# A change to a kernel

A Trainium2 kernel in raw Bass. Each change is traced through the code before it is run; then its result is given, and at the end why.

## The inputs

From the reference program:

~~~python
kernel_name = 'mk_seq_postln_d1_jaxref_r4_920df3'
_drawn_inputs = setup_inputs
def setup_inputs(seed: int=0):
    np.random.seed(seed)
    _w = jnp.asarray
    def _L0_attn_setup():
        import jax, jax.numpy as jnp
        import numpy as np
        B, T, C, H = (2, 512, 256, 16)
        HS = C // H
        def _rope_cos_sin(t, hs):
            pos = jnp.arange(t, dtype=jnp.float32)[:, None]
            i = jnp.arange(1, hs // 2 + 1, dtype=jnp.float32)[None]
            theta = 1.0 / 10000.0 ** (2.0 * (i - 1.0) / hs)
            ang = pos * theta
            return (jnp.cos(ang), jnp.sin(ang))
        def _apply_rope(u, cos, sin):
            u2 = u.reshape(*u.shape[:-1], HS // 2, 2)
            x0, x1 = (u2[..., 0], u2[..., 1])
            c = cos[None, None]
            s = sin[None, None]
            r0 = x0 * c - x1 * s
            r1 = x0 * s + x1 * c
            return jnp.stack([r0, r1], axis=-1).reshape(u.shape)
        key = jax.random.key(seed)
        ks = jax.random.split(key, 5)
        return {'x': jax.random.normal(ks[0], (B, T, C), dtype=jnp.float32), 'W_qkv': jax.random.normal(ks[1], (C, 3 * C), dtype=jnp.float32) * 0.02, 'b_qkv': jax.random.normal(ks[2], (3 * C,), dtype=jnp.float32) * 0.02, 'W_proj': jax.random.normal(ks[3], (C, C), dtype=jnp.float32) * 0.02, 'b_proj': jax.random.normal(ks[4], (C,), dtype=jnp.float32) * 0.02}
    _L0_attn_in = _L0_attn_setup()
    def _L0_ffn_setup():
        import jax, jax.numpy as jnp
        import numpy as np
        B, S, D = (4, 512, 256)
        E = 8
        DFF = 1024
        CAP_FACTOR = 1.25
        key = jax.random.key(seed)
        ks = jax.random.split(key, 4)
        std_gate = float(np.sqrt(0.1 / D))
        inputs = jax.random.normal(ks[0], (B, S, D), dtype=jnp.float32)
        gate_w = jax.random.normal(ks[1], (E, D), dtype=jnp.float32) * std_gate
        w1 = jax.random.normal(ks[2], (E, D, DFF), dtype=jnp.float32) * (1.0 / np.sqrt(D))
        b1 = jnp.zeros((E, DFF), dtype=jnp.float32)
        w2 = jax.random.normal(ks[3], (E, DFF, D), dtype=jnp.float32) * (1.0 / np.sqrt(DFF))
        b2 = jnp.zeros((E, D), dtype=jnp.float32)
        return {'inputs': inputs, 'gate_w': gate_w, 'w1': w1, 'b1': b1, 'w2': w2, 'b2': b2}
    _L0_ffn_in = _L0_ffn_setup()
    _d = {'L0_attn_x': _L0_attn_in['x'], 'L0_attn_W_qkv': _L0_attn_in['W_qkv'], 'L0_attn_b_qkv': _L0_attn_in['b_qkv'], 'L0_attn_W_proj': _L0_attn_in['W_proj'], 'L0_attn_b_proj': _L0_attn_in['b_proj'], 'L0_ffn_gate_w': _L0_ffn_in['gate_w'], 'L0_ffn_w1': _L0_ffn_in['w1'], 'L0_ffn_b1': _L0_ffn_in['b1'], 'L0_ffn_w2': _L0_ffn_in['w2'], 'L0_ffn_b2': _L0_ffn_in['b2']}
    _x0 = _d['L0_attn_x']
    _d['L0_attn_x'] = jax.random.normal(jax.random.fold_in(jax.random.key(seed), 1), (2, 2048, 256), dtype=_x0.dtype)
    del _x0
    return _d
def setup_inputs(seed=0):
    import zlib
    import numpy as np
    out = dict(_drawn_inputs(seed))
    spreads = {'L0_ffn_b1': (0.0, 0.569), 'L0_ffn_b2': (0.0, 0.406)}
    factors = {'L0_attn_W_qkv': 6.14, 'L0_attn_b_qkv': 4.281, 'L0_attn_W_proj': 3.342}
    for name, (base, spread) in spreads.items():
        noise = np.random.default_rng([zlib.crc32(name.encode()), seed]).standard_normal(out[name].shape)
        drawn = base * np.exp(spread * noise) if base else spread * noise
        out[name] = jnp.asarray(drawn.astype(out[name].dtype))
    for name, factor in factors.items():
        out[name] = (out[name] * factor).astype(out[name].dtype)
    return out
~~~

## The kernel

This version passes the check below. Parts that the changes do not touch are left out, as marked.

~~~python
import math
from contextlib import ExitStack
import numpy as np
import concourse.bass as bass
from concourse import mybir
F32 = mybir.dt.float32
BF16 = mybir.dt.bfloat16
F32R = mybir.dt.float32r
U32 = mybir.dt.uint32
ALU = mybir.AluOpType
ACT = mybir.ActivationFunctionType
AX = mybir.AxisListType
P = 128
B, T, C, H = 2, 2048, 256, 16
HS = C // H
KT = C // P
E, DFF = 8, 1024
CAP = math.ceil(1.25 * B * T / E)
CHUNK = 512
NCH = T // CHUNK
TPC = CHUNK // P
QKG = 2 * C // P
SCALE = 1.0 / math.sqrt(HS)
EPS = 1e-5
TERMS = [(0, 0), (0, 1), (1, 0), (1, 1), (0, 2), (2, 0)]
NTERM = len(TERMS)
SROWS = NTERM * HS
NPIECE = 3
KROWS = SROWS + NPIECE
HPU = 4
NG = H // HPU
UNITS = B * NG
VW = 2 * HS
LOWEST = -3.0e38
def in_register(engine, value):
    return value if isinstance(value, int) else engine.to_reg(value)
def project_qkv(nc, x, wqk, wv, bqk, bv2, rope_cos, rope_sin, ident, no_rows, pieces_d, v_d, slots_d):
    with ExitStack() as ctx:
        def sb(name, shape, dt=F32):
            return ctx.enter_context(nc.sbuf_tensor(name, shape, dt))
        def ps(name, shape, dt=F32):
            return ctx.enter_context(nc.psum_tensor(name, shape, dt))
        def sem(name):
            return ctx.enter_context(nc.semaphore(name))
# ... lines 45 to 90 left out
        def _(sp):
            for semaphore in primed:
                sp.sem_inc(semaphore, 1)
            def load_x(b, c):
                k = 2 * b + c // 2
                sp.wait_ge(x_turned[c % 2], 1 + k)
                sp.dma_start(xin[c % 2][:], x[b, c]).then_inc(x_loaded[c % 2], 16)
            def store(b, c):
                done = (NCH * b + c + 1)
                cols = slice(c * CHUNK, (c + 1) * CHUNK)
                sp.wait_ge(v_ready, 1 + 2 * done)
                sp.dma_start(v_d[b, c], vt[c % 2][:].rearrange("p t h w -> p t (h w)")).then_inc(v_stored[c % 2], 16)
                for n, (ready, piece) in enumerate(((hi_ready, hi), (mid_ready, mid), (low_ready, low))):
                    sp.wait_ge(ready, QKG * done)
                    sp.dma_start(pieces_d[b, n, :, :, cols], piece[c % 2][:]).then_inc(pieces_stored[c % 2], 16)
            sp.dma_start(id_s[:], ident).then_inc(id_loaded, 16)
            sp.dma_start(xin[0][:], x[0, 0]).then_inc(x_loaded[0], 16)
            sp.dma_start(wqk_s[:], wqk).then_inc(wqk_loaded, 16)
            sp.dma_start(bqk_s[:], bqk).then_inc(wqk_loaded, 16)
            for part, cols in enumerate((slice(0, CHUNK), slice(CHUNK, T))):
                sp.dma_start(cos_s[:, cols], rope_cos[:, cols]).then_inc(rope_loaded[part], 16)
                sp.dma_start(sin_s[:, cols], rope_sin[:, cols]).then_inc(rope_loaded[part], 16)
                if part == 0:
                    sp.dma_start(wv_s[:], wv).then_inc(wv_loaded, 16)
                    sp.dma_start(bv_s[:], bv2).then_inc(wv_loaded, 16)
                    sp.dma_start(xin[1][:], x[0, 1]).then_inc(x_loaded[1], 16)
            with sp.Fori(0, B - 1) as b:
                for c in range(NCH):
                    if c + 2 < NCH:
                        load_x(b, c + 2)
                    else:
                        load_x(b + 1, c + 2 - NCH)
                    store(b, c)
            sp.dma_start(slots_d, no_rows).then_inc(slots_filled, 16)
            for c in range(NCH):
                if c + 2 < NCH:
                    load_x(B - 1, c + 2)
                store(B - 1, c)
            sp.wait_ge(slots_filled, 16)
            for i in range(2):
                sp.wait_ge(pieces_stored[i], 1 + 16 * NPIECE * B * NCH // 2)
                sp.wait_ge(v_stored[i], 1 + 16 * B * NCH // 2)
        @block.tensor
        def _(pe):
            pe.wait_ge(id_loaded, 16)
            def turn(b, c):
                i, n = c % 2, NCH * b + c
                pe.wait_ge(x_loaded[i], 16 * (2 * b + c // 2 + 1))
                pe.wait_ge(xT_ready, 1 + KT * n)
                for kt in range(KT):
                    for t in range(TPC):
                        last = nc.tensor.transpose(psT[:, kt, t * P:(t + 1) * P],
                                                   xin[i][:, t, kt * P:(kt + 1) * P], id_s[:])
                last.then_inc(x_turned[i], 1)
            def project_qk(b, c):
                i, n = c % 2, NCH * b + c
                pe.wait_ge(xT_ready, 1 + KT * (n + 1))
                pe.wait_ge(raw_ready, 1 + QKG * n)
                for g in range(QKG):
                    for kt in range(KT):
                        last = nc.tensor.matmul(psP[:, g, :], wqk_s[:, kt, g * P:(g + 1) * P], xT[i][:, kt, :],
                                                start=(kt == 0), stop=(kt == KT - 1))
                    last.then_inc(qk_projected, 1)
            def project_v(b, c):
                i, n = c % 2, NCH * b + c
                pe.wait_ge(v_ready, 1 + 2 * n)
                for t in range(TPC):
                    for kt in range(KT):
                        last = nc.tensor.matmul(psV[:, t, :], xT[i][:, kt, t * P:(t + 1) * P], wv_s[:, kt, :],
                                                start=(kt == 0), stop=(kt == KT - 1))
                    if t % 2:
                        last.then_inc(v_projected, 1)
            def batch(b, last_one):
                for c in range(NCH):
                    project_qk(b, c)
                    if c + 1 < NCH:
                        turn(b, c + 1)
                    elif not last_one:
                        turn(b + 1, 0)
                    project_v(b, c)
            turn(0, 0)
            pe.wait_ge(wqk_loaded, 32)
            pe.wait_ge(wv_loaded, 32)
            with pe.Fori(0, B - 1) as b:
                batch(b, False)
            batch(B - 1, True)
        @block.scalar
        def _(act):
            def turn(b, c):
                i = c % 2
                act.wait_ge(x_turned[i], 1 + 2 * b + c // 2 + 1)
                for kt in range(KT):
                    nc.scalar.activation(xT[i][:, kt, :], psT[:, kt, :], ACT.Copy).then_inc(xT_ready, 1)
            def evacuate(b, c, g):
                i, n = c % 2, NCH * b + c
                act.wait_ge(qk_projected, QKG * n + g + 1)
                nc.scalar.activation(raw[i][:, g, :], psP[:, g, :], ACT.Identity,
                                     bias=bqk_s[:, g:g + 1]).then_inc(raw_ready, 1)
            def cut_hi(b, c, g):
                i, n = c % 2, NCH * b + c
                if g == 0:
                    act.wait_ge(pieces_stored[i], 1 + 16 * NPIECE * (2 * b + c // 2))
                act.wait_ge(roped, QKG * n + g + 1)
                nc.scalar.activation(hi[i][:, g, :], raw[i][:, g, :], ACT.Copy).then_inc(hi_ready, 1)
            def cut_mid(b, c, g):
                i, n = c % 2, NCH * b + c
                act.wait_ge(rest_ready, QKG * n + g + 1)
                nc.scalar.activation(mid[i][:, g, :], rots[i][:, g, :], ACT.Copy).then_inc(mid_ready, 1)
            def batch(b, last_one):
                for c in range(NCH):
                    evacuate(b, c, 0)
                    for g in range(QKG):
                        if g + 1 < QKG:
                            evacuate(b, c, g + 1)
                        elif c + 1 < NCH:
                            turn(b, c + 1)
                        elif not last_one:
                            turn(b + 1, 0)
                        cut_hi(b, c, g)
                        if g:
                            cut_mid(b, c, g - 1)
                    cut_mid(b, c, QKG - 1)
            turn(0, 0)
            act.wait_ge(wqk_loaded, 32)
            with act.Fori(0, B - 1) as b:
                batch(b, False)
            batch(B - 1, True)
        @block.vector
        def _(dve):
            for i in range(2):
                nc.vector.memset(vt[i][:], 1.0).then_inc(ones_set, 1)
            dve.wait_ge(ones_set, 2)
            dve.wait_ge(wv_loaded, 32)
            swap = [r ^ 1 for r in range(32)]
            def rope(b, c, g):
                i, n, cols = c % 2, NCH * b + c, slice(c * CHUNK, (c + 1) * CHUNK)
                done = QKG * n + g + 1
                raws = in_register(dve, 1 + done)
                dve.wait_ge(rope_loaded[min(c, 1)], 32)
                dve.wait_ge(raw_ready, raws)
                nc.vector.stream_shuffle(rot[i][:, g, :], raw[i][:, g, :], mask=swap).then_inc(rotated, 1)
                if g:
                    rest(b, c, g - 1)
                dve.wait_ge(rotated, done)
                nc.vector.tensor_tensor(rots[i][:, g, :], rot[i][:, g, :], sin_s[:, cols],
                                        ALU.mult).then_inc(rot_scaled, 1)
                dve.wait_ge(cos_scaled, done)
                dve.wait_ge(rot_scaled, done)
                nc.vector.tensor_tensor(raw[i][:, g, :], xcos[i][:, g, :], rots[i][:, g, :],
                                        ALU.add).then_inc(roped, 1)
            def rest(b, c, g):
                i, done = c % 2, QKG * (NCH * b + c) + g + 1
                dve.wait_ge(hi_ready, done)
                dve.wait_ge(roped, done)
                nc.vector.tensor_tensor(rots[i][:, g, :], raw[i][:, g, :], hi[i][:, g, :],
                                        ALU.subtract).then_inc(rest_ready, 1)
            with dve.Fori(0, B) as b:
                for c in range(NCH):
                    for g in range(QKG):
                        rope(b, c, g)
                    dve.wait_ge(v_stored[c % 2], 1 + 16 * (2 * b + c // 2))
                    for half in range(2):
                        dve.wait_ge(v_projected, 2 * (NCH * b + c) + half + 1)
                        tiles = slice(2 * half, 2 * half + 2)
                        nc.vector.tensor_tensor(vt[c % 2][:, tiles, :, 0:HS],
                                                psV[:, tiles, :].rearrange("p t (h d) -> p t h d", d=HS),
                                                bv_s[:].rearrange("p t (h d) -> p t h d", d=HS),
                                                ALU.add).then_inc(v_ready, 1)
                        if half == 0:
                            rest(b, c, QKG - 1)
        @block.gpsimd
        def _(pool):
            def scale_cos(b, c, g):
                i, n, cols = c % 2, NCH * b + c, slice(c * CHUNK, (c + 1) * CHUNK)
                done = in_register(pool, 1 + QKG * n + g + 1)
                pool.wait_ge(rope_loaded[min(c, 1)], 32)
                pool.wait_ge(raw_ready, done)
                nc.gpsimd.tensor_tensor(xcos[i][:, g, :], raw[i][:, g, :], cos_s[:, cols],
                                        ALU.mult).then_inc(cos_scaled, 1)
            def cut_low(b, c, g):
                i, n = c % 2, NCH * b + c
                pool.wait_ge(mid_ready, QKG * n + g + 1)
                nc.gpsimd.tensor_tensor(low[i][:, g, :], rots[i][:, g, :], mid[i][:, g, :],
                                        ALU.subtract).then_inc(low_ready, 1)
            with pool.Fori(0, B) as b:
                for c in range(NCH):
                    pool.wait_ge(pieces_stored[c % 2], 1 + 16 * NPIECE * (2 * b + c // 2))
                    for g in range(QKG):
                        scale_cos(b, c, g)
                        if g >= 2:
                            cut_low(b, c, g - 2)
                    for g in range(QKG - 2, QKG):
                        cut_low(b, c, g)
ORDER = range(NCH - 1, -1, -1)
STEPS = [(c, kb, max(0, kb * P - c * CHUNK)) for c in ORDER for kb in range(TPC * (c + 1))]
NSTEP = len(STEPS)
LAST = [max(n for n, s in enumerate(STEPS) if s[0] == c) for c in range(NCH)]
DIAG = [n for n, (c, kb, _) in enumerate(STEPS) if kb >= TPC * c]
NQT = T // P
MAXJOBS = [(i, t, j, min(CHUNK, (i + 1) * P - t * CHUNK), t == i // TPC)
           for t in ORDER for i in range(TPC * t, NQT) for j in range(HPU)]
NMAX = len(MAXJOBS)
TURNED = (slice(0, 2), slice(2, 4))
NRING = NMAX + 2
assert NRING % 3 == 0 and NSTEP % 2 == 0
EARLY, FIRST_MAX, END_MAX, TURN_AT = 20, 1, 33, 35
EARLY_EACH = 4
# ... lines 298 to 310 left out
PLAN = max_plan()
EARLY_PLAN = {n: range(min(EARLY, EARLY_EACH * k), min(EARLY, EARLY_EACH * (k + 1)))
              for k, n in enumerate(range(TURN_AT, NSTEP))}
EARLY_REST = range(min(EARLY, EARLY_EACH * (NSTEP - TURN_AT)), EARLY)
def attention(nc, pieces_d, v_d, causal, ident16, o_d):
    with ExitStack() as ctx:
        def sb(name, shape, dt=F32):
            return ctx.enter_context(nc.sbuf_tensor(name, shape, dt))
        def sem(name):
            return ctx.enter_context(nc.semaphore(name))
# ... lines 321 to 333 left out
        scores = [ctx.enter_context(nc.psum_tensor(f"scores{p}", [P, 2, CHUNK], F32)) for p in range(2)]
        ring = [ctx.enter_context(nc.psum_tensor(f"ring{i}", [P, CHUNK], F32)) for i in range(3)]
        out_p = ctx.enter_context(nc.psum_tensor("out_p", [P, CHUNK], F32))
# ... lines 337 to 352 left out
        N_FOLD = 4
# ... lines 354 to 356 left out
        def _(sp):
            for semaphore in primed:
                sp.sem_inc(semaphore, 1)
            def load_chunk(b, g, i, c):
                cols = slice(c * CHUNK, (c + 1) * CHUNK)
                for r, (qp, kp) in enumerate(TERMS):
                    rows = slice(r * HS, (r + 1) * HS)
                    for stack, side, piece in ((q_stack, 0, qp), (k_stack, 1, kp)):
                        sp.dma_start(stack[i][rows, :, cols],
                                     pieces_d[b, piece, side, g, :, :, cols]).then_inc(stack_loaded[i][c], 16)
            def load_v(b, g, i):
                sp.dma_start(v_s[i][:], v_d[b, :, :, :, g]).then_inc(v_loaded[i], 16)
            def load_max(i):
                for pc in range(NPIECE):
                    at = (pc % 2) * HPU * NQT
                    sp.dma_start(q_stack[i][SROWS + pc:SROWS + pc + 1],
                                 max_rows[at:at + HPU * NQT, pc // 2, :]).then_inc(max_loaded[i], 16)
            def store_o(u, b, g, c):
                copied = in_register(sp, 1 + NCH * u + NCH - c)
                sp.wait_ge(const_loaded, 32)
                sp.wait_ge(o_copied, copied)
                sp.dma_start(o_d[NCH * b + c, g], o_s[c % 2][:]).then_inc(o_stored[c % 2], 16)
# ... lines 379 to 409 left out
        def _(pe):
# ... lines 411 to 436 left out
            def max_job(u, i, m):
                qt, t, j, w, _ = MAXJOBS[m]
                if not (isinstance(u, int) and u == 0 and m < 3):
                    pe.wait_ge(ring_read, NRING * u + m - 2)
                nc.tensor.matmul(ring[m % 3][:, 0:w], q_stack[i][0:SROWS, j, qt * P:(qt + 1) * P],
                                 k_stack[i][0:SROWS, j, t * CHUNK:t * CHUNK + w],
                                 start=True, stop=True).then_inc(ring_full, 1)
            def wait_chunk(i, m, uses):
                qt, t, j, _, _ = MAXJOBS[m]
                if (qt, j) == (TPC * t, 0):
                    pe.wait_ge(stack_loaded[i][t], 16 * 2 * NTERM * uses)
# ... lines 448 to 455 left out
            def maxima(u, i, uses, jobs):
                for m in jobs:
                    wait_chunk(i, m, uses)
                    max_job(u, i, m)
# ... lines 460 to 492 left out
        def _(act):
            def exp_step(u, n):
                off = STEPS[n][2]
                for p in range(2):
                    act.wait_ge(scores_ready[p], NSTEP * u + n + 1)
                    if p == 0:
                        act.wait_ge(pv_done[n % 2], 1 + (NSTEP // 2) * u + n // 2)
                    nc.scalar.activation(probs[n % 2][:, 2 * p:2 * p + 2, off:CHUNK], scores[p][:, :, off:CHUNK],
                                         ACT.Exp, scale=SCALE).then_inc(exp_done[p], 1)
            def copy_o(u, c):
                n = LAST[c]
                act.wait_ge(pv_done[n % 2], 1 + (NSTEP // 2) * u + n // 2 + 1)
                act.wait_ge(o_stored[c % 2], 1 + 16 * (2 * u + (NCH - 1 - c) // 2))
                nc.scalar.activation(o_s[c % 2][:], out_p[:], ACT.Copy).then_inc(o_copied, 1)
            def unit(u, ahead):
                for n in range(1, NSTEP):
                    exp_step(u, n)
                    for c in ORDER:
                        if n - 1 == LAST[c]:
                            copy_o(u, c)
                if ahead:
                    exp_step(u + 1, 0)
                copy_o(u, 0)
            exp_step(0, 0)
            with act.Fori(0, UNITS - 1) as u:
                unit(u, True)
            unit(UNITS - 1, False)
        @block.vector
        def _(dve):
            nc.vector.memset(part_max[:], LOWEST).then_inc(maxima_set, 1)
            nc.vector.memset(max_pieces[:], 0.0).then_inc(maxima_set, 1)
            dve.wait_ge(maxima_set, 2)
            dve.wait_ge(const_loaded, 32)
            def read_max(u, m):
                qt, t, j, w, diag = MAXJOBS[m]
                out = part_max[:, qt, j, t:t + 1]
                if diag:
                    full = in_register(dve, NRING * u + m + 1)
                    read = in_register(dve, NRING * u + m - 3)
                    dve.wait_ge(const_loaded, 32)
                    dve.wait_ge(ring_full, full)
                    if not (isinstance(u, int) and u == 0 and m < 4):
                        dve.wait_ge(ring_read, read)
                    nc.vector.tensor_tensor_reduce(out=scratch[:, j, 0:w], in0=ring[m % 3][:, 0:w],
                                                   in1=mask_s[:, CHUNK - w:CHUNK], scale=1.0, scalar=LOWEST,
                                                   op0=ALU.add, op1=ALU.max, accum_out=out).then_inc(ring_read, 1)
                else:
                    dve.wait_ge(ring_full, NRING * u + m + 1)
                    nc.vector.tensor_reduce(out, ring[m % 3][:, 0:w], axis=AX.X, op=ALU.max).then_inc(ring_read, 1)
            def fold_maxima(u):
                dve.wait_ge(ring_read, NRING * u + NMAX)
                nc.vector.tensor_reduce(row_max[:].rearrange("p j i -> p i j"), part_max[:], axis=AX.X,
                                        op=ALU.max).then_inc(fold, 1)
                dve.wait_ge(fold, N_FOLD * u + 1)
                nc.vector.tensor_scalar(max_pieces[:, 0], row_max[:], -1.0, None, ALU.mult).then_inc(fold, 1)
                dve.wait_ge(fold, N_FOLD * u + 2)
                nc.vector.scalar_tensor_tensor(max_rest[:], row_max[:], -1.0, max_pieces[:, 0],
                                               ALU.mult, ALU.subtract).then_inc(fold, 1)
                dve.wait_ge(fold, N_FOLD * u + 3)
                nc.vector.tensor_copy(max_pieces[:, 1], max_rest[:]).then_inc(fold, 1)
                dve.wait_ge(fold, N_FOLD * u + 4)
                nc.vector.tensor_tensor(max_pieces[:, 2], max_rest[:], max_pieces[:, 1],
                                        ALU.subtract).then_inc(pieces_ready, 1)
                for s in range(2):
                    m = NMAX + s
                    dve.wait_ge(ring_full, NRING * u + m + 1)
                    nc.vector.tensor_copy(max_rows[:, s, :],
                                          ring[m % 3][:, 0:P // 2].bitcast(BF16)).then_inc(ring_read, 1)
            for m in range(NMAX):
                read_max(0, m)
            fold_maxima(0)
            with dve.Fori(1, UNITS) as u:
                for m in range(NMAX):
                    read_max(u, m)
                fold_maxima(u)
        @block.gpsimd
        def _(pool):
            for i in range(2):
                nc.gpsimd.memset(k_stack[i][SROWS:KROWS], 1.0).then_inc(ones_set, 1)
            with pool.Fori(0, UNITS) as u:
                for d, n in enumerate(DIAG):
                    off = STEPS[n][2]
                    done = in_register(pool, NSTEP * u + n + 1)
                    pool.wait_ge(const_loaded, 32)
                    for p in range(2):
                        pool.wait_ge(exp_done[p], done)
                    block_ = probs[n % 2][:, :, off:off + P]
                    nc.gpsimd.affine_select(out=block_, in_=block_, compare_op=ALU.is_ge, fill=0.0, base=0,
                                            pattern=[[0, HPU], [1, P]], channel_multiplier=-1).then_inc(masked, 1)
RW = C + 4
PROB, TOKEN = C, C + 1
NOWHERE = 1.0e6
TILES = B * T // P
NBLK = CAP // P
FT = DFF // P
assert CAP == NBLK * P
def project_and_gate(nc, x, o_d, wproj, bproj, gate, ident, before, ones, prefer, slot_base, tok0, slots_d, out_d,
                     w_whole, w_first):
    with ExitStack() as ctx:
        def sb(name, shape, dt=F32):
            return ctx.enter_context(nc.sbuf_tensor(name, shape, dt))
        def ps(name, shape, dt=F32):
            return ctx.enter_context(nc.psum_tensor(name, shape, dt))
        def sem(name):
            return ctx.enter_context(nc.semaphore(name))
# ... lines 598 to 684 left out
        N_GATE = 15
# ... lines 686 to 688 left out
        def _(sp):
            for semaphore in primed:
                sp.sem_inc(semaphore, 1)
            def load(n, i):
                sp.dma_start(o_s[i][:], o_d[n]).then_inc(loaded[i], 16)
                sp.dma_start(x_s[i][:], x[n]).then_inc(loaded[i], 16)
            def load_two_ahead(n, i):
                turned, summed = in_register(sp, TPC * (n + 1)), in_register(sp, n + 1)
                sp.wait_ge(w_loaded, 16 * (n_w - 1))
                sp.wait_ge(o_turned, turned)
                sp.wait_ge(xb_ready, summed)
                load(n + 2, i)
            def store(n, i):
                done = in_register(sp, 1 + TPC * (n + 1))
                sp.wait_ge(w_loaded, 16 * (n_w - 1))
                sp.wait_ge(plain_ready, done)
                sp.dma_start(out_d[n], plain[i][:]).then_inc(plain_stored[i], 16)
            load(0, 0)
            for dst, src in ((id_s, ident), (bproj_s, bproj), (wproj_s, wproj), (gate_s, gate), (before_s, before),
                             (ones_s, ones), (prefer_s, prefer), (slot_base_s, slot_base), (token_s, tok0)):
                sp.dma_start(dst[:], src).then_inc(w_loaded, 16)
            load(1, 1)
            load_two_ahead(0, 0)
            with sp.Fori(0, NC3 // 2 - 2) as k:
                for i in (1, 0):
                    n = 2 * k + 2 - i
                    load_two_ahead(n, i)
                    store(n - 1, 1 - i)
            load_two_ahead(NC3 - 3, 1)
            for dst, src in zip(w_whole, w_first):
                sp.dma_start(dst[:], src).then_inc(w_first_loaded, 16)
            for n in range(NC3 - 4, NC3):
                store(n, n % 2)
            for i in range(2):
                sp.wait_ge(plain_stored[i], 1 + 16 * NC3 // 2)
            sp.wait_ge(w_first_loaded, 32)
# ... lines 725 to 753 left out
            def turn_x1(n, i):
                pe.wait_ge(rows_ready, TPC * (n + 1))
                for kt in range(KT):
                    for t in range(TPC):
                        last = nc.tensor.transpose(psD[:, kt, t * P:(t + 1) * P],
                                                   rows[i][:, t, kt * P:(kt + 1) * P], id_s[:])
                last.then_inc(x1_turned, 1)
# ... lines 761 to 814 left out
        def _(act):
            act.wait_ge(w_loaded, 16 * (n_w - 1))
            act.wait_ge(set_up, 2)
            def copy_yT(n, t):
                act.wait_ge(y_turned, TPC * n + t + 1)
                nc.scalar.activation(yT[t % 2][:], psB[:], ACT.Copy).then_inc(yT_ready, 1)
            def deviations(n, i):
                act.wait_ge(mv_ready, TPC * (n + 1))
                nc.scalar.activation(std[i][:], mv[i][:, :, 1], ACT.Sqrt, bias=eps_s[:]).then_inc(std_ready, 1)
                act.wait_ge(var_step, 2 * (n + 1))
                nc.scalar.activation(std2[i][:], var2[i][:], ACT.Sqrt, bias=eps_s[:]).then_inc(std2_ready, 1)
            def copy_x1T(n):
                act.wait_ge(x1_turned, n + 1)
                for kt in range(KT):
                    nc.scalar.activation(x1T[:, kt, :], psD[:, kt, :], ACT.Copy).then_inc(x1T_ready, 1)
            def exponentials(n):
                act.wait_ge(shifted_ready, n + 1)
                nc.scalar.activation(expd[:], shifted[:], ACT.Exp).then_inc(exp_ready, 1)
            def plain_rows(n, i, h, tiles):
                if tiles[0] == 0:
                    act.wait_ge(rstd2_ready, n + 1)
                    act.wait_ge(plain_stored[i], 1 + 16 * h)
                for t in tiles:
                    nc.scalar.activation(plain[i][:, t, :], rows[i][:, t, 0:C], ACT.Copy,
                                         scale=rstd2[i][:, t:t + 1]).then_inc(plain_ready, 1)
            def both(n, i, h_before):
                copy_yT(n, 0)
                plain_rows(n - 1, 1 - i, h_before, (0, 1))
                copy_yT(n, 1)
                plain_rows(n - 1, 1 - i, h_before, (2, 3))
                copy_yT(n, 2)
                copy_x1T(n - 1)
                copy_yT(n, 3)
                exponentials(n - 1)
                deviations(n, i)
            for t in range(TPC):
                copy_yT(0, t)
            deviations(0, 0)
            with act.Fori(0, NC3 // 2 - 1) as k:
                both(2 * k + 1, 1, k)
                both(2 * k + 2, 0, k)
            both(NC3 - 1, 1, NC3 // 2 - 1)
            copy_x1T(NC3 - 1)
            plain_rows(NC3 - 1, 1, NC3 // 2 - 1, range(TPC))
            exponentials(NC3 - 1)
        @block.vector
        def _(dve):
# ... lines 862 to 876 left out
            def residual(n, i, t):
# ... lines 878 to 886 left out
                dve.wait_ge(set_up, 4)
                dve.wait_ge(stat_ready, done)
                nc.vector.bn_aggr(mv[i][:, t, :], stats[t % 2][:]).then_inc(mv_ready, 1)
            def norm_chunk(n, i, h):
# ... lines 891 to 900 left out
                for t in range(TPC):
                    nc.vector.tensor_scalar(rows[i][:, t, 0:C], res[i][:, t, :], mv[i][:, t, 0:1],
                                            rstd[i][:, t:t + 1], ALU.subtract, ALU.mult).then_inc(rows_ready, 1)
            def norm_plain(n, i):
                dve.wait_ge(std2_ready, n + 1)
                nc.vector.reciprocal(rstd2[i][:], std2[i][:]).then_inc(rstd2_ready, 1)
            def step(n, k, instruction):
                instruction.then_inc(gate_step, 1)
            def wait_step(n, k):
                dve.wait_ge(gate_step, N_GATE * n + k)
            def per_tile(ap):
                return ap.unsqueeze(2).to_broadcast([P, TPC, E])
            def choose(n):
                dve.wait_ge(logits_ready, n + 1)
                step(n, 1, nc.vector.tensor_reduce(top[:], logits, axis=AX.X, op=ALU.max))
                wait_step(n, 1)
                nc.vector.tensor_tensor(shifted[:], logits, per_tile(top[:]), ALU.subtract).then_inc(shifted_ready, 1)
                dve.wait_ge(shifted_ready, n + 1)
                step(n, 2, nc.vector.scalar_tensor_tensor(wanted[:], shifted[:], 0.0, prefer_s[:],
# ... lines 920 to 924 left out
            def place(n, i):
# ... lines 926 to 947 left out
                nc.vector.tensor_tensor(slot[i][:], slot1[:], dropped[:], ALU.add).then_inc(slots_ready, 1)
            def both(n, i, h, last=False):
                norm_plain(n - 1, 1 - i)
                normalise(n, 2)
# ... lines 952 to 978 left out
        @block.gpsimd
        def _(pool):
            for i in range(2):
                nc.gpsimd.dma_start(primer[i:i + 1, :], ident[i:i + 1, :]).then_inc(rows_sent[i], 16)
            pool.wait_ge(w_loaded, 16 * (n_w - 1))
            def add_bias(n, i, h):
                pool.wait_ge(loaded[i], 32 * (h + 1))
                if not (isinstance(n, int) and n == 0):
                    pool.wait_ge(res_ready, 1 + TPC * (n - 1))
                nc.gpsimd.tensor_tensor(xb[i][:], x_s[i][:], bproj_s[:].unsqueeze(1).to_broadcast([P, TPC, C]),
                                        ALU.add).then_inc(xb_ready, 1)
            def send(n, i):
                done = in_register(pool, 1 + (n + 1))
                pool.wait_ge(w_loaded, 16 * (n_w - 1))
                pool.wait_ge(slots_ready, done)
                for t in range(TPC):
                    nc.gpsimd.indirect_dma_start(
                        slots_d, bass.IndirectOffsetOnAxis(ap=slot[i][:, t:t + 1], axis=0),
                        rows[i][:, t, :], None, bounds_check=E * CAP - 1, oob_is_err=False,
                    ).then_inc(rows_sent[i], 16)
            add_bias(0, 0, 0)
            add_bias(1, 1, 0)
            with pool.Fori(0, NC3 // 2 - 1) as k:
                add_bias(2 * k + 2, 0, k + 1)
                send(2 * k, 0)
                add_bias(2 * k + 3, 1, k + 1)
                send(2 * k + 1, 1)
            for n in (NC3 - 2, NC3 - 1):
                send(n, n % 2)
            for i in range(2):
                pool.wait_ge(rows_sent[i], 16 + 16 * TPC * NC3 // 2)
def experts(nc, slots_d, w_whole, w1, b1, w2, b2, ident, out_d):
    with ExitStack() as ctx:
        def sb(name, shape, dt=F32):
            return ctx.enter_context(nc.sbuf_tensor(name, shape, dt))
        def ps(name, shape, dt=F32):
            return ctx.enter_context(nc.psum_tensor(name, shape, dt))
        def sem(name):
            return ctx.enter_context(nc.semaphore(name))
# ... lines 1018 to 1020 left out
        w_hi = [[sb(f"w1_hi{i}", [P, KT, DFF], F32R), sb(f"w2_hi{i}", [P, FT, C], F32R)] for i in range(2)]
        w_lo = [[sb(f"w1_lo{i}", [P, KT, DFF], F32R), sb(f"w2_lo{i}", [P, FT, C], F32R)] for i in range(2)]
        b1_s = [sb(f"b1_s{i}", [P, FT]) for i in range(2)]
        b2_s = [sb(f"b2_s{i}", [P, C]) for i in range(2)]
        xe = [sb(f"xe{i}", [P, NBLK, RW]) for i in range(2)]
        token = [sb(f"token{i}", [P, NBLK], U32) for i in range(2)]
        x_hi = [sb(f"x_hi{i}", [P, NBLK * KT, P], F32R) for i in range(2)]
        x_lo = [sb(f"x_lo{i}", [P, NBLK * KT, P], F32R) for i in range(2)]
        h_whole = [sb(f"h_whole{i}", [P, CAP]) for i in range(2)]
        h_hi = sb("h_hi", [P, FT, CAP], F32R)
        h_lo = sb("h_lo", [P, FT, CAP], F32R)
        eo = [sb(f"eo{i}", [P, C]) for i in range(2)]
        z = [sb(f"z{i}", [P, C]) for i in range(2)]
        stats = [sb(f"p4_stats{i}", [P, 6]) for i in range(2)]
        mv = [sb(f"p4_mv{i}", [P, 2]) for i in range(2)]
        std = [sb(f"p4_std{i}", [P, 1]) for i in range(2)]
        rstd = [sb(f"p4_rstd{i}", [P, 1]) for i in range(2)]
        fin = [sb(f"fin{i}", [P, NBLK, C]) for i in range(2)]
        psX = [ps(f"psX{i}", [P, CHUNK]) for i in range(2)]
        psH = [ps(f"psH{i}", [P, CHUNK]) for i in range(4)]
        psY = [ps(f"psY{i}", [P, CHUNK]) for i in range(2)]
        PARTS = [(0, 3), (3, NBLK)]
        PAIRS = [(blk, kt) for blk in range(NBLK) for kt in range(KT)]
        TURNS = [PAIRS[k:k + 4] for k in range(0, len(PAIRS), 4)]
        NT = len(TURNS)
        ALL_TURNS = range(NT)
        TURNS_AT = {2: (0, 1), 3: (2,)}
        TURNS_AFTER = {0: (0, 1), 2: (2,)}
        CUTS = [(0, slice(0, 1)), (0, slice(1, KT)), (1, slice(0, FT // 2)), (1, slice(FT // 2, FT))]
        NCUT = len(CUTS)
        const_loaded = sem("p4_const")
        eps_set = sem("p4_eps_set")
        w_loaded = sem("p4_w")
        w_hi_ready = sem("w_hi_ready")
        w_lo_ready = sem("w_lo_ready")
        xe_loaded = [sem(f"p4_xe{i}") for i in range(2)]
        turned = sem("turned")
        x_hi_ready = sem("x_hi_ready")
        x_lo_ready = sem("x_lo_ready")
        up_done = sem("up_done")
        relu_done = sem("relu_done")
        h_hi_ready = sem("h_hi_ready")
        h_lo_ready = sem("h_lo_ready")
        y_done = sem("y_done")
        eo_ready = sem("eo_ready")
        z_ready = sem("z_ready")
        stat_ready = sem("p4_stat")
        mv_ready = sem("p4_mvr")
        std_ready = sem("p4_stdr")
        rstd_ready = sem("p4_rstdr")
        fin_ready = sem("fin_ready")
        token_ready = sem("token_ready")
        sent = [sem(f"sent{i}") for i in range(2)]
        block = ctx.enter_context(nc.Block())
        @block.sync
        def _(sp):
            def load_weights(e):
                for dst, src in zip(w_whole, (w1, w2)):
                    sp.dma_start(dst[:], src[e]).then_inc(w_loaded, 16)
            def load_rows(e, i):
                for dst, src in ((xe, slots_d), (b1_s, b1), (b2_s, b2)):
                    sp.dma_start(dst[i][:], src[e]).then_inc(xe_loaded[i], 16)
            sp.dma_start(id_s[:], ident).then_inc(const_loaded, 16)
            load_rows(0, 0)
            load_rows(1, 1)
            sp.wait_ge(w_lo_ready, NCUT)
            load_weights(1)
            with sp.Fori(0, E // 2 - 1) as k:
                for i in range(2):
                    e = 2 * k + i
                    cut = in_register(sp, NCUT * (e + 2))
                    used = in_register(sp, NBLK * (e + 1))
                    sp.wait_ge(const_loaded, 16)
                    sp.wait_ge(z_ready, used)
                    load_rows(e + 2, i)
                    sp.wait_ge(const_loaded, 16)
                    sp.wait_ge(w_lo_ready, cut)
                    load_weights(e + 2)
        @block.tensor
        def _(pe):
# ... lines 1101 to 1111 left out
            def up(e, i):
                pe.wait_ge(w_lo_ready, NCUT * e + NCUT // 2)
                pe.wait_ge(x_lo_ready, NT * (e + 1))
                for ft in range(FT):
                    cols = slice(ft * P, (ft + 1) * P)
                    if not (isinstance(e, int) and e == 0 and ft < 2):
                        pe.wait_ge(relu_done, 2 * FT * e + 2 * (ft - 1))
                    for part, (b0, b1_) in enumerate(PARTS):
                        out = psH[2 * (ft % 2) + part][:, 0:(b1_ - b0) * P]
# ... lines 1121 to 1128 left out
            def down(e, i, uses_next):
                pe.wait_ge(w_lo_ready, NCUT * (e + 1))
                for blk in range(NBLK):
                    n, slots = NBLK * e + blk, slice(blk * P, (blk + 1) * P)
# ... lines 1133 to 1137 left out
                    for ft in range(FT):
                        if blk == 0:
                            pe.wait_ge(h_lo_ready, FT * e + ft + 1)
                        nc.tensor.matmul(out, h_hi[:, ft, slots], w_hi[i][1][:, ft, :], start=(ft == 0), stop=False)
                        nc.tensor.matmul(out, h_hi[:, ft, slots], w_lo[i][1][:, ft, :], start=False, stop=False)
# ... lines 1143 to 1157 left out
        def _(act):
            def take_turn(e, i, groups):
                for s in groups:
                    group = TURNS[s]
                    act.wait_ge(turned, NT * e + s + 1)
                    nc.scalar.activation(x_hi[i][:, 4 * s:4 * s + len(group), :].rearrange("p a q -> p (a q)"),
                                         psX[s % 2][:, 0:len(group) * P], ACT.Copy).then_inc(x_hi_ready, 1)
            def relu(e, i):
                for ft in range(FT):
                    for part, (b0, b1_) in enumerate(PARTS):
                        act.wait_ge(up_done, 2 * (FT * e + ft) + part + 1)
                        if part == 0 and not (isinstance(e, int) and e == 0 and ft < 2):
                            act.wait_ge(h_lo_ready, FT * e + ft - 1)
                        nc.scalar.activation(h_whole[ft % 2][:, b0 * P:b1_ * P],
                                             psH[2 * (ft % 2) + part][:, 0:(b1_ - b0) * P],
                                             ACT.Relu, bias=b1_s[i][:, ft:ft + 1]).then_inc(relu_done, 1)
            def cut_weights(e, i, piece):
                if piece == 0 and not (isinstance(e, int) and e == 0):
                    act.wait_ge(w_loaded, 32 * e)
                m, part = CUTS[piece]
                nc.scalar.activation(w_hi[i][m][:, part, :], w_whole[m][:, part, :],
                                     ACT.Copy).then_inc(w_hi_ready, 1)
            def deviation(e, blk):
                act.wait_ge(mv_ready, NBLK * e + blk + 1)
                nc.scalar.activation(std[blk % 2][:], mv[blk % 2][:, 1:2], ACT.Sqrt,
                                     bias=eps_s[:]).then_inc(std_ready, 1)
            def expert(e, i):
                relu(e, i)
                for blk in range(NBLK):
                    if blk < NCUT:
                        cut_weights(e + 1, 1 - i, blk)
                    deviation(e, blk)
                    take_turn(e + 1, 1 - i, TURNS_AFTER.get(blk, ()))
            act.wait_ge(eps_set, 1)
            for piece in range(NCUT):
                cut_weights(0, 0, piece)
            take_turn(0, 0, ALL_TURNS)
            expert(0, 0)
            with act.Fori(0, E // 2 - 1) as k:
                for i in range(2):
                    expert(2 * k + 1 + i, 1 - i)
            relu(E - 1, 1)
            for blk in range(NBLK):
                deviation(E - 1, blk)
        @block.vector
        def _(dve):
            nc.vector.memset(eps_s[:], EPS).then_inc(eps_set, 1)
            def cut_rows(e, i, groups):
                for s in groups:
                    group = TURNS[s]
                    dve.wait_ge(x_hi_ready, NT * e + s + 1)
                    hi, lo = (x[i][:, 4 * s:4 * s + len(group), :].rearrange("p a q -> p (a q)") for x in (x_hi, x_lo))
                    nc.vector.tensor_tensor(lo, psX[s % 2][:, 0:len(group) * P], hi, ALU.subtract).then_inc(x_lo_ready, 1)
            def cut_hidden(e):
                for ft in range(FT):
                    dve.wait_ge(relu_done, 2 * (FT * e + ft + 1))
                    nc.vector.tensor_copy(h_hi[:, ft, :], h_whole[ft % 2][:]).then_inc(h_hi_ready, 1)
                    dve.wait_ge(h_hi_ready, FT * e + ft + 1)
                    nc.vector.tensor_tensor(h_lo[:, ft, :], h_whole[ft % 2][:], h_hi[:, ft, :],
                                            ALU.subtract).then_inc(h_lo_ready, 1)
            def combine(e, i, blk):
                n, h = NBLK * e + blk, blk % 2
                dve.wait_ge(y_done, n + 1)
                nc.vector.tensor_tensor(eo[h][:], psY[h][:, 0:C], b2_s[i][:], ALU.add).then_inc(eo_ready, 1)
                dve.wait_ge(eo_ready, n + 1)
                nc.vector.scalar_tensor_tensor(z[h][:], eo[h][:], xe[i][:, blk, PROB:PROB + 1],
                                               xe[i][:, blk, 0:C], ALU.mult, ALU.add).then_inc(z_ready, 1)
                dve.wait_ge(z_ready, n + 1)
                nc.vector.bn_stats(stats[h][:], z[h][:]).then_inc(stat_ready, 1)
                done = in_register(dve, n + 1)
                dve.wait_ge(eps_set, 1)
                dve.wait_ge(stat_ready, done)
                nc.vector.bn_aggr(mv[h][:], stats[h][:]).then_inc(mv_ready, 1)
            def norm(e, i, blk):
                n, h = NBLK * e + blk, blk % 2
                dve.wait_ge(std_ready, n + 1)
                nc.vector.reciprocal(rstd[h][:], std[h][:]).then_inc(rstd_ready, 1)
                dve.wait_ge(rstd_ready, n + 1)
                nc.vector.tensor_scalar(fin[i][:, blk, :], z[h][:], mv[h][:, 0:1], rstd[h][:, 0:1],
                                        ALU.subtract, ALU.mult).then_inc(fin_ready, 1)
            def finish(e, i, uses, last=False):
                dve.wait_ge(xe_loaded[i], 48 * uses)
                dve.wait_ge(sent[i], 16 + 16 * NBLK * (uses - 1))
                nc.vector.tensor_copy(token[i][:], xe[i][:, :, TOKEN]).then_inc(token_ready, 1)
                for blk in range(NBLK):
                    combine(e, i, blk)
                    if blk:
                        norm(e, i, blk - 1)
                    if blk and not last:
                        cut_rows(e + 1, 1 - i, TURNS_AFTER.get(blk - 1, ()))
                norm(e, i, NBLK - 1)
            for piece, (m, part) in enumerate(CUTS):
                dve.wait_ge(w_hi_ready, piece + 1)
                nc.vector.tensor_tensor(w_lo[0][m][:, part, :], w_whole[m][:, part, :], w_hi[0][m][:, part, :],
                                        ALU.subtract).then_inc(w_lo_ready, 1)
            cut_rows(0, 0, ALL_TURNS)
            with dve.Fori(0, E // 2 - 1) as k:
                for i in range(2):
                    e = 2 * k + i
                    cut_hidden(e)
                    finish(e, i, k + 1)
            cut_hidden(E - 2)
            finish(E - 2, 0, E // 2)
            cut_hidden(E - 1)
            finish(E - 1, 1, E // 2, last=True)
        @block.gpsimd
        def _(pool):
            for i in range(2):
                nc.gpsimd.dma_start(primer[i:i + 1, :], ident[i:i + 1, :]).then_inc(sent[i], 16)
            def cut_weights(e, i, piece):
                pool.wait_ge(w_hi_ready, NCUT * e + piece + 1)
                m, part = CUTS[piece]
                nc.gpsimd.tensor_tensor(w_lo[i][m][:, part, :], w_whole[m][:, part, :], w_hi[i][m][:, part, :],
                                        ALU.subtract).then_inc(w_lo_ready, 1)
            def expert(e, i, last):
                for blk in range(NBLK):
                    if blk < NCUT and not last:
                        cut_weights(e + 1, 1 - i, blk)
                    done = in_register(pool, NBLK * e + blk + 1)
                    pool.wait_ge(eps_set, 1)
                    if blk == 0:
                        pool.wait_ge(token_ready, e + 1)
                    pool.wait_ge(fin_ready, done)
                    nc.gpsimd.indirect_dma_start(
                        out_d, bass.IndirectOffsetOnAxis(ap=token[i][:, blk:blk + 1], axis=0),
                        fin[i][:, blk, :], None, bounds_check=B * T - 1, oob_is_err=False,
                    ).then_inc(sent[i], 16)
            with pool.Fori(0, E // 2 - 1) as k:
                for i in range(2):
                    expert(2 * k + i, i, False)
            expert(E - 2, 0, False)
            expert(E - 1, 1, True)
            for i in range(2):
                pool.wait_ge(sent[i], 16 + 16 * NBLK * (E // 2))
def constants():
    bf = mybir.dt.np(BF16)
    row = np.arange(P)
    pos = np.arange(T, dtype=np.float32)[None]
    theta = (1.0 / np.float32(10000.0) ** (2.0 * (row % HS // 2).astype(np.float32) / HS)).astype(np.float32)
    angle = pos * theta[:, None]
    sign = np.where(row % 2 == 0, -1.0, 1.0).astype(np.float32)[:, None]
    causal = np.zeros((P, CHUNK), np.float32)
    causal[:, CHUNK - P:] = np.where(row[:, None] >= row[None], 0.0, LOWEST)
    no_row = np.zeros((P, RW), np.float32)
    no_row[:, TOKEN] = NOWHERE
    eye = np.eye(P, dtype=np.float32)
    return {
        "rope_cos": np.cos(angle).astype(np.float32),
        "rope_sin": (np.sin(angle) * sign).astype(np.float32),
        "causal": causal,
        "no_row": no_row,
        "ident": eye,
        "ident16": eye.astype(bf),
        "before": (row[:, None] < row[None]).astype(bf),
        "ones16": np.ones((P, P), bf),
        "prefer": np.broadcast_to((E - np.arange(E)).astype(np.float32), (P, TPC, E)).copy(),
        "slot_base": np.broadcast_to((CAP * np.arange(E)).astype(np.float32), (P, TPC, E)).copy(),
        "tok0": (row[:, None] + P * np.arange(TPC)[None]).astype(np.float32),
    }
def program(nc, a, out, scratch):
# ... lines 1318 to 1328 left out
    with (nc.sbuf_tensor("w1_whole", [P, KT, DFF], F32) as w1_whole,
          nc.sbuf_tensor("w2_whole", [P, FT, C], F32) as w2_whole):
        w_whole = (w1_whole, w2_whole)
# ... lines 1332 to 1338 left out
def kernel(L0_attn_x, L0_attn_W_qkv, L0_attn_b_qkv, L0_attn_W_proj, L0_attn_b_proj, L0_ffn_gate_w,
# ... lines 1340 to 1361 left out
    a = {k: nc.dram_tensor(k, v.shape, mybir.dt.from_np(v.dtype), kind="ExternalInput").ap() for k, v in arrays.items()}
    out = nc.dram_tensor("out", [B, T, C], F32, kind="ExternalOutput").ap()
    scratch = [nc.dram_tensor(n, s, dt, kind="Internal").ap() for n, s, dt in (
# ... lines 1365 to 1369 left out
~~~

## The check

Each version is built for the chip and then run in the instruction-level simulator with its race detector on. The run must end, and the outputs must be finite and agree with the reference within bounds. A version can fail by a data race, a semaphore race, a deadlock, NaN or inf, wrong values, a read of memory that it has not written, or a refusal by the build. The simulator fills memory that was never written with NaN and refuses most reads of bytes that still belong to an earlier tile. The race detector takes semaphore waits and drains, with what follows from them, as order. Queue order serves between TensorE's matmuls and transposes, except in the row-tile case below; on another engine it does not order a compute instruction's write after an earlier compute instruction's read, whatever the distance. It also counts as data races, when nothing orders them, two engines on one PSUM bank and 32-partition quadrant, reads included; two matmuls from different row tiles of one tiling mode into one bank and quadrant; and two Pool instructions in which different Q7 cores both read or both write the same 16 partitions, the cores being counted from each operand's start partition. A wait on an engine's compute instruction covers its earlier compute instructions. Most reads of SBUF or PSUM bytes last written under another tensor's name are refused, padding included.

## Change 1, to the kernel above

~~~diff
--- before.py
+++ after.py
@@ -1048,6 +1048,8 @@
         TURNS_AFTER = {0: (0, 1), 2: (2,)}
         CUTS = [(0, slice(0, 1)), (0, slice(1, KT)), (1, slice(0, FT // 2)), (1, slice(FT // 2, FT))]
         NCUT = len(CUTS)
+        UP_CUTS = {1: 0, 2: 1}
+        DOWN_CUTS = {2: 2, 5: 3}
         const_loaded = sem("p4_const")
         eps_set = sem("p4_eps_set")
         w_loaded = sem("p4_w")
@@ -1208,8 +1210,15 @@
                     dve.wait_ge(x_hi_ready, NT * e + s + 1)
                     hi, lo = (x[i][:, 4 * s:4 * s + len(group), :].rearrange("p a q -> p (a q)") for x in (x_hi, x_lo))
                     nc.vector.tensor_tensor(lo, psX[s % 2][:, 0:len(group) * P], hi, ALU.subtract).then_inc(x_lo_ready, 1)
-            def cut_hidden(e):
+            def cut_weights(e, i, piece):
+                m, part = CUTS[piece]
+                dve.wait_ge(w_hi_ready, NCUT * e + piece + 1)
+                nc.vector.tensor_tensor(w_lo[i][m][:, part, :], w_whole[m][:, part, :], w_hi[i][m][:, part, :],
+                                        ALU.subtract).then_inc(w_lo_ready, 1)
+            def cut_hidden(e, i):
                 for ft in range(FT):
+                    if ft in DOWN_CUTS:
+                        cut_weights(e, i, DOWN_CUTS[ft])
                     dve.wait_ge(relu_done, 2 * (FT * e + ft + 1))
                     nc.vector.tensor_copy(h_hi[:, ft, :], h_whole[ft % 2][:]).then_inc(h_hi_ready, 1)
                     dve.wait_ge(h_hi_ready, FT * e + ft + 1)
@@ -1245,38 +1254,35 @@
                         norm(e, i, blk - 1)
                     if blk and not last:
                         cut_rows(e + 1, 1 - i, TURNS_AFTER.get(blk - 1, ()))
+                    if blk in UP_CUTS and not last:
+                        cut_weights(e + 1, 1 - i, UP_CUTS[blk])
                 norm(e, i, NBLK - 1)
-            for piece, (m, part) in enumerate(CUTS):
-                dve.wait_ge(w_hi_ready, piece + 1)
-                nc.vector.tensor_tensor(w_lo[0][m][:, part, :], w_whole[m][:, part, :], w_hi[0][m][:, part, :],
-                                        ALU.subtract).then_inc(w_lo_ready, 1)
+            for piece in UP_CUTS.values():
+                cut_weights(0, 0, piece)
             cut_rows(0, 0, ALL_TURNS)
             with dve.Fori(0, E // 2 - 1) as k:
                 for i in range(2):
                     e = 2 * k + i
-                    cut_hidden(e)
+                    cut_hidden(e, i)
                     finish(e, i, k + 1)
-            cut_hidden(E - 2)
+            cut_hidden(E - 2, 0)
             finish(E - 2, 0, E // 2)
-            cut_hidden(E - 1)
+            cut_hidden(E - 1, 1)
             finish(E - 1, 1, E // 2, last=True)
         @block.gpsimd
         def _(pool):
             for i in range(2):
                 nc.gpsimd.dma_start(primer[i:i + 1, :], ident[i:i + 1, :]).then_inc(sent[i], 16)
-            def cut_weights(e, i, piece):
-                pool.wait_ge(w_hi_ready, NCUT * e + piece + 1)
-                m, part = CUTS[piece]
-                nc.gpsimd.tensor_tensor(w_lo[i][m][:, part, :], w_whole[m][:, part, :], w_hi[i][m][:, part, :],
-                                        ALU.subtract).then_inc(w_lo_ready, 1)
-            def expert(e, i, last):
+            def expert(e, i):
                 for blk in range(NBLK):
-                    if blk < NCUT and not last:
-                        cut_weights(e + 1, 1 - i, blk)
-                    done = in_register(pool, NBLK * e + blk + 1)
-                    pool.wait_ge(eps_set, 1)
                     if blk == 0:
-                        pool.wait_ge(token_ready, e + 1)
+                        listed = in_register(pool, e + 1)
+                        done = in_register(pool, NBLK * e + 1)
+                        pool.wait_ge(eps_set, 1)
+                        pool.wait_ge(token_ready, listed)
+                    else:
+                        done = in_register(pool, NBLK * e + blk + 1)
+                        pool.wait_ge(eps_set, 1)
                     pool.wait_ge(fin_ready, done)
                     nc.gpsimd.indirect_dma_start(
                         out_d, bass.IndirectOffsetOnAxis(ap=token[i][:, blk:blk + 1], axis=0),
@@ -1284,9 +1290,9 @@
                     ).then_inc(sent[i], 16)
             with pool.Fori(0, E // 2 - 1) as k:
                 for i in range(2):
-                    expert(2 * k + i, i, False)
-            expert(E - 2, 0, False)
-            expert(E - 1, 1, True)
+                    expert(2 * k + i, i)
+            expert(E - 2, 0)
+            expert(E - 1, 1)
             for i in range(2):
                 pool.wait_ge(sent[i], 16 + 16 * NBLK * (E // 2))
 def constants():
~~~

### Trace

1. Hunks, in order.
   - `UP_CUTS = {1: 0, 2: 1}` and `DOWN_CUTS = {2: 2, 5: 3}` are added. They map a block or an `ft` to a piece of `CUTS`.
   - DVE gains `cut_weights(e, i, piece)`. It reads `w_whole[m]` and `w_hi[i][m]`, writes `w_lo[i][m]`, waits on `w_hi_ready` and increments `w_lo_ready`.
   - `cut_hidden(e, i)` cuts pieces 2 and 3 of expert e at ft 2 and 5.
   - `finish` cuts pieces 0 and 1 of expert e+1 at blk 1 and 2. The prologue cuts only pieces 0 and 1 of expert 0.
   - Pool loses `cut_weights`. Its `expert` puts `listed` and `done` in registers and keeps the waits on `eps_set`, `token_ready` and `fin_ready`.

2. Sizes. CAP = ceil(1.25*4096/8) = 640, so NBLK = 5, FT = 8, KT = 2, NCUT = 4. PAIRS has 10 entries, so NT = 3. Pieces 0 and 1 are the two halves of w1, and pieces 2 and 3 are the halves of w2.

3. Does the count on `w_lo_ready` still name the right pieces? DVE order is 0,1 of expert 0 (count 2), then 2,3 of expert 0 in `cut_hidden(0, 0)` (4), then 0,1 of expert 1 in `finish(0)` (6), then 2,3 of expert 1 (8). At the end, `finish(E - 2, ...)` gives 30 and `cut_hidden(E - 1, 1)` gives 32. `finish(E - 1, last=True)` adds none. `up` waits for `NCUT * e + NCUT // 2`: 2, 6, ..., 30, exactly the w1 halves. `down` waits for `NCUT * (e + 1)`: 4, 8, ..., 32, exactly all four. All increments now come from one engine's queue in that order, so no wait is met by a substitute increment.

4. Are the `w_hi` waits matched? ACT cuts expert 0 up front (1 to 4), then in `expert(e)` pieces 0 to 3 of e+1 at blk 0 to 3. DVE waits `NCUT * e + piece + 1`. Expert 1 piece 0 needs 5, expert 7 piece 3 needs 32. ACT runs `expert(0)` and, with k = 0..2, experts 1 to 6, so the total is 4 + 28 = 32. The waits are met by the named instruction.

5. Can `finish(e)` block for ever? Take e = 0. At blk 1 DVE wants w_hi 5. ACT issues it at blk 0 after `relu(0)`, waiting `w_loaded` 32. SP sends those loads after `sp.wait_ge(w_lo_ready, NCUT)`, i.e. 4, which `cut_hidden(0, 0)` reached at ft 5. That is before `finish(0)`, so this closes.
   At blk 2 DVE wants w_hi 6. Before it ACT has `deviation(0, 0)`, fed by `combine` of blk 0, and `take_turn` of groups 0 and 1, whose `x_hi` DVE already required at blk 1 through `cut_rows`. Moreover `norm(e, i, 1)` in the same trip needs `std_ready` 2, which ACT issues after the piece 1 cut. The new wait adds nothing later than that one.

6. A middle trip, e = 3. SP's iteration e = 2 would bring expert 4: it waits `z_ready` 15, from `finish(2)`, then `w_lo_ready` 4*4 = 16, reached at ft 5 of `cut_hidden(3, 1)`. ACT needs `w_loaded` 128 at blk 0 of `expert(3)`, after `relu(3)`. `relu(3)` needs only `up_done` and `h_lo_ready`, neither of which depends on expert 4's weights. Last trip of SP, e = 5: `z_ready` 30 and `w_lo_ready` 28, the latter from `cut_hidden(6, 0)`, then the load of expert 7. DVE wants w_hi 29 only in `finish(6)`. No cycle.

7. Can the late pieces in `cut_hidden` lock against PE or ACT? At ft 2 DVE wants w_hi 4e+3, which ACT issued at blk 2 of `expert(e-1)` before its `deviation`; DVE's `norm` of block 2 waited for that deviation. Piece 3 sits likewise before the deviation of block 3. For expert 0 the ACT prologue does both. PE is held at `down` until ft 5, but all of `up(e)` precedes `down(e)`'s wait on h_lo as well: relu needs `up_done`, not `down`. For `up(e)`, its second wait `x_lo_ready` at NT*(e+1) is met by `cut_rows` of group 2 at blk 3 of the previous `finish`, after both UP cuts, so the w_lo wait cannot be the later one. For expert 0 `cut_rows(0, 0, ALL_TURNS)` also follows them. The PE loop and parts of `up`, `down` and the turn are left out; the argument does not use them beyond up, then down.

8. Does a new w_lo write overtake an old PE read? `w_lo[1 - i]` for e+1 was read by expert e-1. DVE waits for `w_hi_ready`, and ACT issued that after `relu(e)`, which waited on `up_done` of expert e, a PE instruction behind `down(e - 1)`. The w2 halves come later still under the same kind of chain. The chain also orders DVE's own earlier write of that buffer, since PE waited for it. Closed by `act.wait_ge(up_done, ...)`.

9. Does ACT overwrite `w_hi`, or SP overwrite `w_whole`, under DVE's delayed read? `w_whole` is one shared pair. `sp.wait_ge(w_lo_ready, cut)` with `NCUT * (e + 2)` counts the completed DVE subtraction of piece 3, and DVE had waited for ACT's piece 3. Both readers are done. ACT's next `w_hi` write follows `w_loaded`, hence the same count; it also writes the other index of the pair. Closed.

10. Pool after the removal. Did its cuts carry a needed wait? The scatter reads `token[i]` and `fin[i]`, covered by `token_ready` at e+1 and `fin_ready` at 5e+blk+1. For blk above 0 the token wait of blk 0 still precedes. `finish` guards both buffers with `sent[i]` at 16 + 80*(uses - 1), unaffected. Outside the loop `in_register` returns the plain integer. Pool now issues its sends with no dependence on weights, so DVE's `sent` wait can only be met earlier.

11. Operand legality. `w_whole` F32 minus `w_hi` F32R into F32R on VectorE is the shape and dtype of the old prologue. All start at partition 0, so the Trainium skill's hang rule for two SBUF inputs in different quadrants does not apply. No PSUM is involved and no tensor grows. The shared DVE/GpSimd port costs time only. Every piece is written before `up` or `down` reads it, by the counts of step 3.

12. Registers: DVE's waits in the loop gain a few expressions in e of the form other waits there use. Pool holds two values at blk 0. No printed line shows a limit reached.

13. Weighing. No fault has been found. The riskiest access is DVE's late read of `w_whole[1]` at ft 5 against the reload of the shared buffer, closed by `sp.wait_ge(w_lo_ready, cut)` and, for the first reload, `sp.wait_ge(w_lo_ready, NCUT)`. The values computed are the same subtractions. The forecast is that the version passes; the residue is in the left-out PE lines.

Verdict before the run: it passes the check (chance of passing: 91 in 100).

### Result

The version passed the check. It also gave the right result on a Trainium2 chip.

## Why change 1 passed

A near version failed with a data race:

~~~text
RaceCondition: Single-core race (core 0)
READ(w2_whole) without proper synchronization with prior op WRITE(w2_whole) that updates p4_w to 32, but this READ only waited on p4_w >= 0. The prior op is SDMA packets on HWDGE queue of SP (qSPDynamicHW) engines 0,1,2,3,4,5,6,7,8,9,10,11,12,13,14,15 (#543 on engine 0).
Prior Instruction I-9297 :  SP DMACopy out=[dt.float32@w2_whole_set:[[2048, 128], [256, 8], [1, 256]]] in=[dt.float32@w2_set+262144:[[256, 128], [32768, 8], [1, 256]]] queue=qSPDynamicHW mode=Copy oob_is_err=True cce_op=AluOpType.bypass single_packet=False ant_dge_precooked=True  update:S[p4_w]+=16
[cut]
~~~

From that version to this one:

~~~diff
--- before.py
+++ after.py
@@ -1218,5 +1218,5 @@
             def cut_hidden(e, i):
                 for ft in range(FT):
-                    if ft in DOWN_CUTS and not (isinstance(e, int) and e == 0):
+                    if ft in DOWN_CUTS:
                         cut_weights(e, i, DOWN_CUTS[ft])
                     dve.wait_ge(relu_done, 2 * (FT * e + ft + 1))
@@ -1258,5 +1258,5 @@
                         cut_weights(e + 1, 1 - i, UP_CUTS[blk])
                 norm(e, i, NBLK - 1)
-            for piece in range(NCUT):
+            for piece in UP_CUTS.values():
                 cut_weights(0, 0, piece)
             cut_rows(0, 0, ALL_TURNS)
~~~

The fragile place is the single shared `w_whole` pair. SP reloads it with expert 1's weights after `sp.wait_ge(w_lo_ready, NCUT)`, so the fourth increment must be the last read of expert 0's weights. Here the prologue `for piece in UP_CUTS.values():` cuts pieces 0 and 1 (count 2), and `cut_hidden(0)` cuts pieces 2 and 3 at `ft` 2 and 5 (count 4). The reload then follows every DVE read, and each later `cut` of `NCUT * (e + 2)` also names a final subtraction.

The near version cut all four pieces in the prologue. It meant to skip expert 0 with `not (isinstance(e, int) and e == 0)`. But `e = 2 * k + i` is built from the `Fori` variable, so it is never a Python int and the guard never skips. The first trip cut pieces 2 and 3 a second time, while count 4, already met, let `load_weights(1)` start.

The message fits: the write raises `p4_w` to 32, which is the second DMA of the first `load_weights`. Its source offset 262144 is 1024 * 256, expert 1's `w2`. The read "only waited on p4_w >= 0". The reader is likely DVE's repeated piece 2 or 3, as the printed part does not name it. The rule, that a count must cover the last reader before a reload, comes from the code and the message.

The trace in hindsight. The forecast was right. Step 3 decided it by counting 2, 4, 6, 8 up to 32 with each piece cut once. Steps 5 and 9 tied count 4 and `NCUT * (e + 2)` to the reload of `w_whole`, the very access that raced in the near version.

Step 10 is false in "with no dependence on weights". The scatter of block 1 waits for `fin_ready`. DVE issues `norm(e, i, 1)` at blk 2, behind `cut_weights` at blk 1, which waits for `w_hi_ready`. Its "can only be met earlier" therefore does not follow. The absence of a cycle rests on steps 5 to 7.

Steps 7 and 8 lean on PE's up-then-down order, partly left out, and step 12 on no visible register limit. The pass settles those doubts for this version.

To carry over. When part of a counted job moves from a prologue into a `Fori` body, recount which increment meets the wait that reloads the shared source. Check also that no `isinstance(e, int)` guard is relied on to skip the loop's first trip.
